# A change to a kernel

A Trainium2 kernel in raw Bass. Each change is traced through the code before it is run; then its result is given, and at the end why.

## The inputs

From the reference program:

~~~python
kernel_name = 'mk_pixart_seq_d1_seqx_r4_5fe24f'
~~~

The reference program's inputs, by name, type and shape:

~~~text
x: float32 [16, 256, 256]
cond_1024: float32 [16, 256]
ctx_1024: float32 [16, 256, 256]
L0_xcond_W_mod: float32 [256, 1536]
L0_xcond_b_mod: float32 [1536]
L0_xcond_W_qkv: float32 [256, 768]
L0_xcond_b_qkv: float32 [768]
L0_xcond_W_proj: float32 [256, 256]
L0_xcond_b_proj: float32 [256]
L0_xcond_W_qc: float32 [256, 256]
L0_xcond_b_qc: float32 [256]
L0_xcond_W_kvc: float32 [256, 512]
L0_xcond_b_kvc: float32 [512]
L0_xcond_W_cproj: float32 [256, 256]
L0_xcond_b_cproj: float32 [256]
L0_xcond_W_mlp1: float32 [256, 1024]
L0_xcond_b_mlp1: float32 [1024]
L0_xcond_W_mlp2: float32 [1024, 256]
L0_xcond_b_mlp2: float32 [256]
~~~

## The kernel

This version passes the check below. Parts that the changes do not touch are left out, as marked.

~~~python
import concourse.bass as bass
from concourse import mybir
from contextlib import ExitStack
fp32 = mybir.dt.float32
f32r = mybir.dt.float32r
ALU = mybir.AluOpType
ACT = mybir.ActivationFunctionType
AXIS = mybir.AxisListType
B, N, H, NH, MLP = 16, 256, 256, 16, 1024
HD = H // NH
CB = H // 128
NB = N // 128
FB = MLP // 128
PAIRS = NH // 2
EPS = 1e-6
SCALE = HD ** -0.5
HI, LO = 0, 1
NSCAN, NPV, NBANK = 2, 2, 2
FIRST, LAST = -1, B + 2
SP_PLAN = {
    "A": [("gate_a", 0, 1), ("gate_m", -3, 4), ("max_y1", -2, 8), ("x_in", 2, 9), ("k_x", 1, 10), ("q_y0", -1, 12),
          ("max_x0", 0, 13), ("q_x", 1, 15), ("q_y1", -1, 15)],
    "B": [("max_x1", 0, 0), ("c_in", 1, 1), ("max_y0", -1, 4), ("k_y", 0, 4), ("out", -3, 4)],
}
PE_PLAN = {
    "A": [("up0a", -3, 0), ("up1a", -3, 0), ("up0b", -3, 0), ("up1b", -3, 0), ("pv_x3", -1, 1), ("max_y1", -2, 1),
          ("v_xa", 0, 2), ("v_xb", 0, 2), ("T_x", 1, 3), ("up2a", -3, 3), ("up2b", -3, 5), ("out_xa", -1, 5),
          ("out_xb", -1, 5), ("k_xa", 1, 7), ("k_xb", 1, 7), ("up3a", -3, 7), ("up3b", -3, 7), ("pv_y0", -2, 7),
          ("T_y", -1, 8), ("max_x0", 0, 9), ("pv_y1", -2, 9), ("q_ya", -1, 9), ("q_yb", -1, 9), ("q_xa", 1, 12),
          ("q_xb", 1, 13), ("pv_y2", -2, 14)],
    "B": [("pv_y3", -2, 0), ("max_x1", 0, 0), ("v_ya", -1, 1), ("v_yb", -1, 1), ("down0a", -3, 1), ("down0b", -3, 3),
          ("T_c", 0, 3), ("out_ya", -2, 5), ("out_yb", -2, 5), ("pv_x0", 0, 5), ("k_ya", 0, 7), ("k_yb", 0, 7),
          ("max_y0", -1, 8), ("pv_x1", 0, 8), ("T_m", -2, 10), ("down1a", -3, 12), ("down1b", -3, 14),
          ("pv_x2", 0, 14)],
}
ACT_PLAN = {
    "A": [("up0", -3, 0), ("up1", -3, 0), ("max_y1", -2, 2), ("v_x", 0, 2), ("T_x", 1, 3), ("up2", -3, 5),
          ("k_x", 1, 6), ("up3", -3, 7), ("T_y", -1, 7), ("q_y", -1, 9), ("max_x0", 0, 9), ("q_x", 1, 13)],
    "B": [("max_x1", 0, 0), ("v_y", -1, 2), ("T_c", 0, 3), ("k_y", 0, 7), ("max_y0", -1, 8), ("T_m", -2, 12)],
}
DVE_PLAN = {
    "A": [("pt_x1", -1, 0), ("pn_x1", -1, 1), ("po_x1", -1, 3), ("stats_c", 0, 4), ("out_x", -1, 5),
          ("stats_y", -1, 5), ("norm_y", -1, 7), ("k_x", 1, 7), ("T_y", -1, 8), ("pt_y0", -2, 8), ("q_y", -1, 10),
          ("pn_y0", -2, 15), ("q_x", 1, 15), ("po_y0", -2, 15)],
    "B": [("pt_y1", -2, 1), ("pn_y1", -2, 1), ("po_y1", -2, 3), ("down0", -3, 3), ("T_c", 0, 4), ("out_y", -2, 5),
          ("stats_m", -2, 5), ("k_y", 0, 8), ("pt_x0", 0, 10), ("pn_x0", 0, 12), ("down1", -3, 13),
          ("stats_x", 2, 15), ("po_x0", 0, 15)],
}
POOL_PLAN = {
    "A": [("gate", -1, 0), ("norm_x", 1, 3), ("T_x", 1, 4), ("x2_bias", -3, 4), ("x_bias", 0, 5), ("root_y", -1, 15)],
    "B": [("norm_c", 0, 0), ("sum0", -3, 6), ("norm_m", -2, 6), ("T_m", -2, 10), ("sum1", -3, 11),
          ("x1_bias", -1, 13)],
}
BANKED = {"up0", "up1", "up2", "up3", "max_x0", "max_x1", "max_y0", "max_y1", "out_x", "out_y", "T_c", "T_y", "T_x",
          "T_m", "k_x", "q_x", "k_y", "q_y", "v_x", "v_y", "down0", "down1"}
HALVED = BANKED - {"T_c", "T_y", "T_x", "T_m", "max_x0", "max_x1", "max_y0", "max_y1"}
def within(b):
    return 0 <= b < B
def counts():
    use, scans, scores, groups, n = {}, {}, {}, {}, [0, 0, 0, 0]
    filled = []
    for t in range(FIRST, LAST + 1):
        for letter, scan, attend in (("A", ("x", t), ("y", t - 2)), ("B", ("y", t - 1), ("x", t))):
            if within(scan[1]):
                scans[scan] = n[1]
                n[1] += NH
            if within(attend[1]):
                scores[attend] = n[2]
                n[2] += NH
            for name, shift, _ in PE_PLAN[letter]:
                if not within(t + shift):
                    continue
                stage = name[:-1] if name[:-1] in HALVED else name
                if stage in BANKED and name[-1] != "b":
                    use[stage, t + shift] = n[0]
                    n[0] += 1
                if stage in BANKED and name[-1] != "a":
                    filled.append(use[stage, t + shift])
                if name[:2] == "pv":
                    assert n[3] == scores[name[3], t + shift] // 4 + int(name[4])
                    groups[name, t + shift] = n[3]
                    n[3] += 1
    assert filled == list(range(n[0]))
    return use, scans, scores, groups
USE, SCANS, SCORES, GROUPS = counts()
USER = {n: stage for stage, n in USE.items()}
def build(nc, x, ctx_in, cond, bias, rows_in, bv_rows, wm1, wm2, wqk, wvx, wqc, wkvc, wo, wup, wdown, out):
    def head_of(half, g, j):
        return (2 * (2 * half + g) + j // 2) + PAIRS * (j % 2)
    def wait(eng, sem, value):
        if value > 0:
            eng.wait_ge(sem, value)
    es = ExitStack()
    with es:
        def sb(name, shape, dt=fp32):
            return es.enter_context(nc.sbuf_tensor(name, shape, dt))
        def sem(name):
            return es.enter_context(nc.semaphore(name))
        def dram(name, shape, dt=fp32):
            return nc.dram_tensor(name, shape, dt, kind="Internal").ap()
        W = sb("W", [128, 2, 5120], f32r)
        def weight(start, blocks, cols):
            return [W[:, part, start:start + blocks * cols].rearrange("p (c n) -> p c n", c=blocks)
                    for part in (HI, LO)]
        w_qk = weight(0, CB, 2 * H)
        w_v = weight(1024, CB, H)
        w_qc = weight(1536, CB, H)
        w_kvc = weight(2048, CB, 2 * H)
        w_up = weight(3072, CB, MLP)
        w_down = sb("w_down", [128, FB, H])
        w_out = {s: sb(f"w_out_{s}", [128, 2, H]) for s in "xy"}
        w_gated = sb("w_gated", [128, 2, H])
        QS = {"x": [sb(f"QS_x{i}", [128, PAIRS, N], f32r) for i in range(2)],
              "y": [sb("QS_y", [128, PAIRS, N], f32r)] * 2}
        KS = {s: [sb(f"KS_{s}{i}", [128, PAIRS, N], f32r) for i in range(2)] for s in "xy"}
        SQ = {s: sb(f"SQ_{s}", [128, 2, 2, N], f32r) for s in "xy"}
        SK = sb("SK", [128, 2, 2, N], f32r)
        V = {s: sb(f"V_{s}", [128, NB, NH, 32]) for s in "xy"}
        P = sb("P", [128, 8, NB, N])
        xT = {k: sb(f"xT_{k}", [128, 2, CB, N], f32r) for k in "xyc"}
        xT["m"] = xT["y"]
        xn = {k: sb(f"xn_{k}", [128, NB, H]) for k in "xy"}
        xn["c"], xn["m"] = xn["x"], xn["y"]
        xm = sb("xm", [128, CB, N])
        HH = sb("HH", [128, FB, N])
        x_in = [sb(f"x_in{i}", [128, NB, H]) for i in range(2)]
        c_in = sb("c_in", [128, NB, H])
        x_bias = sb("x_bias", [128, NB, H])
        x1 = sb("x1", [128, NB, H])
        x1_bias = sb("x1_bias", [128, NB, H])
        x2 = sb("x2", [128, NB, H])
        x2_bias = sb("x2_bias", [128, NB, H])
        y = sb("y", [128, NB, H])
        PT = sb("PT", [128, 2, 8, 32])
        PN = sb("PN", [128, 8, 2, HD])
        OT = sb("OT", [128, 2, N])
        rsum = sb("rsum", [128, 2, 8])
        MX = {s: sb(f"MX_{s}", [128, 2, NB, 2, PAIRS // 2], f32r) for s in "xy"}
        MT = [sb(f"MT{i}", [PAIRS, N], f32r) for i in range(2)]
# ... lines 140 to 145 left out
        ident = sb("ident", [128, 128])
        bias_cols = sb("bias_cols", [128, 28])
        bc_c = sb("bc_c", [128, H])
        gate_a = sb("gate_a", [128, 2, H])
        gate_m = sb("gate_m", [128, 2, H])
        silu = sb("silu", [128, 4, CB * B])
        mod_all = sb("mod_all", [128, B, 8])
        bv = sb("bv", [128, 2, 2, B])
        flat_P = P[:, :, :, :].rearrange("p a b c -> p (a b c)")
        raw_m1 = flat_P[:, 0:1024].rearrange("p (c n) -> p c n", c=CB)
        raw_m2 = flat_P[:, 1024:3072].rearrange("p (c n) -> p c n", c=CB)
        raw_qk = flat_P[:, 3072:4096]
        flat_V = V["y"][:, :, :, :].rearrange("p a h d -> p (a h d)")
        raw_v, raw_qc, raw_kvc = flat_V[:, 0:512], flat_V[:, 512:1024], flat_P[:, 0:1024]
        raw_up = HH[:, :, :].rearrange("p a b -> p (a b)")
        rows = HH[0:B, 0:5, :]
        d_gate = dram("d_gate", (B, 4 * H))
        d_c = dram("d_c", (1, H))
        scan_bank = [es.enter_context(nc.psum_tensor(f"scan{i}", [128, 512], fp32)) for i in range(NSCAN)]
        score_bank = [es.enter_context(nc.psum_tensor(f"score{i}", [128, 512], fp32)) for i in range(2)]
        pv_bank = [es.enter_context(nc.psum_tensor(f"pv{i}", [128, 512], fp32)) for i in range(NPV)]
        bank = [es.enter_context(nc.psum_tensor(f"bank{i}", [128, 512], fp32)) for i in range(NBANK)]
        s_ident = sem("s_ident")
        s_ones = sem("s_ones")
        s_cond = sem("s_cond")
        s_bias = sem("s_bias")
        s_rows = sem("s_rows")
        s_wm = [sem(f"s_wm{i}") for i in range(2)]
        s_raw = [sem(f"s_raw{i}") for i in range(5)]
        s_wout = sem("s_wout")
        s_wdown = sem("s_wdown")
        s_whi = sem("s_whi")
        s_wlo = sem("s_wlo")
        s_exp0 = sem("s_exp0")
        s_silu = sem("s_silu")
        s_mod = sem("s_mod")
        s_modC = sem("s_modC")
        s_rowsC = sem("s_rowsC")
        s_gateD = sem("s_gateD")
        s_bc = sem("s_bc")
        s_x, s_c = [sem(f"s_x_in{i}") for i in range(2)], sem("s_c")
        s_gate_a, s_gate_m = sem("s_gate_a"), sem("s_gate_m")
        s_out = sem("s_out")
        s_load = {k: sem(f"s_load_{k}") for k in ("q_x", "k_x", "q_y0", "q_y1", "k_y")}
        s_row = {s: [sem(f"s_row_{s}{i}") for i in range(2)] for s in "xy"}
        s_full = sem("s_full")
        s_hi = {k: sem(f"s_hi_{k}") for k in ("T_y", "T_c", "q_x", "k_x", "q_y", "k_y")}
        s_lo = {k: sem(f"s_lo_{k}") for k in ("q_x", "k_x", "q_y", "k_y")}
        s_xm = {k: sem(f"s_xm_{k}") for k in "xm"}
        s_xT_hi = {k: sem(f"s_xT_hi_{k}") for k in "xm"}
        s_xT = {k: sem(f"s_xT_{k}") for k in "xycm"}
        s_V = {s: sem(f"s_V_{s}") for s in "xy"}
        s_MT = {s: [sem(f"s_MT_{s}{i}") for i in range(2)] for s in "xy"}
        s_HH = sem("s_HH")
        s_scan_full, s_scan_done = sem("s_scan_full"), sem("s_scan_done")
        s_score_full, s_exp = sem("s_score_full"), sem("s_exp")
        s_pv, s_pt, s_rc, s_pn, s_OT = sem("s_pv"), sem("s_pt"), sem("s_rc"), sem("s_pn"), sem("s_OT")
        s_stats = {k: sem(f"s_stats_{k}") for k in "xycm"}
        s_mv = {k: sem(f"s_mv_{k}") for k in "xycm"}
        s_ve = {k: sem(f"s_ve_{k}") for k in "xycm"}
        s_rstd = {k: sem(f"s_rstd_{k}") for k in "xycm"}
        s_xn = {k: sem(f"s_xn_{k}") for k in "xycm"}
        s_x_bias, s_x1, s_x1_bias, s_x2, s_x2_bias = (sem(n) for n in ("s_x_bias", "s_x1", "s_x1_bias", "s_x2",
                                                                      "s_x2_bias"))
        s_gated = sem("s_gated")
        s_y = [sem(f"s_y{a}") for a in range(NB)]
        s_sum = [sem(f"s_sum{a}") for a in range(NB)]
        block = es.enter_context(nc.Block())
        MODC, QXC, KXC, QYC, KYC, MLPC = 0, 12, 14, 16, 18, 20
        PARTS = ((HI, HI), (HI, LO), (LO, HI))
        RAW = ((raw_qk, 0), (raw_v, 1024), (raw_qc, 1536), (raw_kvc, 2048), (raw_up, 3072))
        LOADS = 6 * 16
        def full(eng, name, b):
            n = USE[name, b]
            eng.wait_ge(s_full, n + 1)
            return bank[n % NBANK]
        def emptied(name, b):
            kind, s = name[:2], name[2:]
            if kind == "up":
                return s_HH, FB // 2 * b + int(s) + 1
            if kind == "ma":
                return s_MT[name[4]][int(name[5])], b + 1
            if kind == "do":
                return s_y[int(name[4])], b + 1
            return {"T_x": s_xm["x"], "T_m": s_xm["m"], "T_y": s_xT["y"], "T_c": s_xT["c"], "v_x": s_V["x"],
                    "v_y": s_V["y"], "out_x": s_x1, "out_y": s_x2, **s_lo}[name], b + 1
        def run(plan, letter, t, slot, tasks):
            for s in range(NH):
                slot(s)
                for name, shift, at in plan[letter]:
                    if at == s and within(t + shift):
                        tasks[name](t + shift)
        def half_index(s, b, half):
            return GROUPS[f"pv_{s}{2 * half}", b] // 2
        @block.sync
        def _(sp):
            sp.dma_start(x_in[0][:, :, :], x[0].rearrange("(a p) c -> p a c", p=128)).then_inc(s_x[0], 16)
            sp.dma_start(bias_cols[:, :], bias).then_inc(s_bias, 16)
            sp.dma_start(raw_qk, wqk).then_inc(s_raw[0], 16)
            sp.dma_start(raw_v, wvx).then_inc(s_raw[1], 16)
            sp.dma_start(raw_m2, wm2).then_inc(s_wm[1], 16)
            sp.dma_start(rows, rows_in).then_inc(s_rows, 16)
            for i, s in enumerate("xy"):
                sp.dma_start(w_out[s][:, :, :], wo[i]).then_inc(s_wout, 16)
            sp.dma_start(bv[:, :, :, :], bv_rows).then_inc(s_wout, 16)
            sp.dma_start(c_in[:, :, :], ctx_in[0].rearrange("(a p) c -> p a c", p=128)).then_inc(s_c, 16)
            sp.dma_start(raw_qc, wqc).then_inc(s_raw[2], 16)
            sp.wait_ge(s_mod, 1)
            sp.dma_start(raw_kvc, wkvc).then_inc(s_raw[3], 16)
# ... lines 255 to 267 left out
            def half_stack(half, b):
# ... lines 269 to 272 left out
                for c, part in enumerate((HI, HI, LO)):
                    if half == 0 and part == LO:
                        sp.wait_ge(s_lo["q_y"], b + 1)
                    for par in range(2):
# ... lines 277 to 280 left out
            def maxima(s, half, b):
                sp.wait_ge(s_MT[s][half], b + 1)
                sp.dma_start(QS[s][b % 2][3 * HD:3 * HD + 65:64, 4 * half:4 * half + 4, :].bitcast(fp32),
                             MT[half][:, :].bitcast(fp32)).then_inc(s_row[s][half], 16)
            def load_gate_a(b):
                if b > 0:
                    sp.wait_ge(s_gated, b)
                    sp.wait_ge(s_x_bias, b)
                sp.dma_start(gate_a[:, :, :], d_gate[b:b + 1, 0:2 * H].rearrange("a (k n) -> a k n", k=2)
                             .to_broadcast([128, 2, H])).then_inc(s_gate_a, 16)
            def load_gate_m(b):
                if b > 0:
                    sp.wait_ge(s_y[1], b)
                    sp.wait_ge(s_x2_bias, b)
                sp.dma_start(gate_m[:, :, :], d_gate[b:b + 1, 2 * H:4 * H].rearrange("a (k n) -> a k n", k=2)
                             .to_broadcast([128, 2, H])).then_inc(s_gate_m, 16)
            def load_x(b):
                if b == 0:
                    return
                if b >= 2:
                    sp.wait_ge(s_x_bias, b - 1)
                    sp.wait_ge(s_xn["x"], b - 1)
                sp.dma_start(x_in[b % 2][:, :, :], x[b].rearrange("(a p) c -> p a c", p=128)).then_inc(s_x[b % 2], 16)
            def load_c(b):
                if b == 0:
                    return
                sp.wait_ge(s_xn["c"], b)
                sp.dma_start(c_in[:, :, :], ctx_in[b].rearrange("(a p) c -> p a c", p=128)).then_inc(s_c, 16)
            def store(b):
                for a in range(NB):
                    sp.wait_ge(s_sum[a], b + 1)
                sp.dma_start(out[b].rearrange("(a p) c -> p a c", p=128), y[:, :, :]).then_inc(s_out, 16)
# ... lines 313 to 321 left out
            for t in range(FIRST, LAST + 1):
                if t == 0:
                    sp.dma_start(w_down[:, :, :], wdown).then_inc(s_wdown, 16)
                    sp.wait_ge(s_rowsC, 2)
                    sp.dma_start(d_gate.rearrange("b (k n) -> b k n", k=4), rows[:, 0:4, :]).then_inc(s_gateD, 16)
                    sp.dma_start(d_c.rearrange("a (k n) -> a k n", k=1), rows[0:1, 4:5, :]).then_inc(s_gateD, 16)
                    sp.wait_ge(s_gateD, 32)
                    sp.dma_start(raw_up, wup).then_inc(s_raw[4], 16)
# ... lines 330 to 335 left out
        def _(pool):
# ... lines 337 to 343 left out
            def root(k, b):
                pool.wait_ge(s_mv[k], b + 1)
                nc.gpsimd.tensor_tensor(var_eps[k][:, :], mv[k][:, :, 1], eps[:, :], ALU.add).then_inc(s_ve[k], 1)
                pool.wait_ge(s_ve[k], b + 1)
                nc.gpsimd.tensor_tensor(rstd[k][:, :], var_eps[k][:, :], minus_half[:, :],
                                        ALU.pow).then_inc(s_rstd[k], 1)
# ... lines 350 to 362 left out
            def split(k, b):
                pool.wait_ge(s_xm[k], b + 1)
                if k == "x":
                    wait(pool, s_V["x"], b)
                else:
                    pool.wait_ge(s_lo["q_y"], min(b + 2, B))
                nc.gpsimd.tensor_copy(xT[k][:, HI, :, :], xm[:, :, :]).then_inc(s_xT_hi[k], 1)
                pool.wait_ge(s_xT_hi[k], b + 1)
                nc.gpsimd.tensor_tensor(xT[k][:, LO, :, :], xm[:, :, :], xT[k][:, HI, :, :].bitcast(fp32),
                                        ALU.subtract).then_inc(s_xT[k], 1)
            def gate(b):
                if b == 0:
                    pool.wait_ge(s_wout, 16 * 3)
                pool.wait_ge(s_gate_a, 16 * (b + 1))
                wait(pool, s_x1, b)
                nc.gpsimd.tensor_tensor(w_gated[:, :, :], w_out["x"][:, :, :],
                                        gate_a[:, 0:1, :].to_broadcast([128, 2, H]), ALU.mult).then_inc(s_gated, 1)
            def biased_x(b):
                pool.wait_ge(s_gate_a, 16 * (b + 1))
                pool.wait_ge(s_x[b % 2], 16 * (b // 2 + 1))
                wait(pool, s_x1, b)
                nc.gpsimd.tensor_tensor(x_bias[:, :, :], x_in[b % 2][:, :, :],
                                        gate_a[:, 1:2, :].to_broadcast([128, NB, H]), ALU.add).then_inc(s_x_bias, 1)
            def biased_x1(b):
                if b == 0:
                    pool.wait_ge(s_bc, 16)
                pool.wait_ge(s_x1, b + 1)
                wait(pool, s_x2, b)
                nc.gpsimd.tensor_tensor(x1_bias[:, :, :], x1[:, :, :],
                                        bc_c[:, :].unsqueeze(1).to_broadcast([128, NB, H]),
                                        ALU.add).then_inc(s_x1_bias, 1)
            def biased_x2(b):
                pool.wait_ge(s_gate_m, 16 * (b + 1))
                pool.wait_ge(s_x2, b + 1)
                for a in range(NB):
                    wait(pool, s_sum[a], b)
                nc.gpsimd.tensor_tensor(x2_bias[:, :, :], x2[:, :, :],
                                        gate_m[:, 1:2, :].to_broadcast([128, NB, H]), ALU.add).then_inc(s_x2_bias, 1)
            def total(a, b):
                pool.wait_ge(s_y[a], b + 1)
                pool.wait_ge(s_x2_bias, b + 1)
                nc.gpsimd.tensor_tensor(y[:, a, :], y[:, a, :], x2_bias[:, a, :], ALU.add).then_inc(s_sum[a], 1)
            tasks = {
# ... lines 406 to 408 left out
                "norm_m": lambda b: norm("m", x2, b),
                "T_x": lambda b: split("x", b),
                "T_m": lambda b: split("m", b),
                "gate": gate, "x_bias": biased_x, "x1_bias": biased_x1, "x2_bias": biased_x2,
                "sum0": lambda b: total(0, b), "sum1": lambda b: total(1, b),
            }
            for t in range(FIRST, LAST + 1):
                run(POOL_PLAN, "A", t, lambda s: None, tasks)
                run(POOL_PLAN, "B", t, lambda s: None, tasks)
                if t == -1:
                    nc.gpsimd.memset(V["x"][:, :, :, :], 1.0).then_inc(s_ones, 1)
                    nc.gpsimd.memset(KS["x"][1][:, :, :].bitcast(fp32), 1.0)
                    pool.wait_ge(s_wlo, 3)
                    nc.gpsimd.memset(V["y"][:, :, :, :], 1.0)
                    for i in range(2):
                        last = nc.gpsimd.memset(KS["y"][i][:, :, :].bitcast(fp32), 1.0)
                    last.then_inc(s_ones, 1)
        @block.tensor
        def _(pe):
            def modulation(part, to, blocks, raw):
                for k, blk in enumerate(blocks):
                    for c in range(CB):
                        last = nc.tensor.matmul(to[:, k * B:(k + 1) * B], raw[:, c, blk * 128:(blk + 1) * 128],
                                                silu[:, 3, c * B:(c + 1) * B], start=(c == 0), stop=(c == CB - 1))
                last.then_inc(s_mod, 1)
            def gates():
                pe.wait_ge(s_modC, 1)
                for i, c0 in enumerate((0, 3 * H)):
                    for c in range(CB):
                        nc.tensor.matmul(score_bank[0][0:B, i * H:(i + 1) * H], silu[:, 3, c * B:(c + 1) * B],
                                         raw_m2[:, c, c0:c0 + H], start=(c == 0), stop=(c == CB - 1))
                pe.wait_ge(s_wout, 16 * 3)
                for i, s in enumerate("xy"):
                    for half in range(2):
                        last = nc.tensor.matmul(pv_bank[0][0:B, i * H:(i + 1) * H], bv[:, i, half, :],
                                                w_out[s][:, half, :], start=(half == 0), stop=(half == 1))
                last.then_inc(s_mod, 1)
            def take(name, b):
                n = USE[name, b]
                if n >= NBANK:
                    pe.wait_ge(*emptied(*USER[n - NBANK]))
                return bank[n % NBANK]
            def transposes(name, k, b):
                pe.wait_ge(s_xn[k], b + 1)
                to = take(name, b)
                for c in range(CB):
                    for a in range(NB):
                        last = nc.tensor.transpose(to[:, c * N + a * 128:c * N + (a + 1) * 128],
                                                   xn[k][:, a, c * 128:(c + 1) * 128], ident[:, :])
                last.then_inc(s_full, 1)
            def halves(name, f):
                def first(b):
                    f(b, 0, take(name, b))
                def second(b):
                    f(b, 1, bank[USE[name, b] % NBANK]).then_inc(s_full, 1)
                return {name + "a": first, name + "b": second}
            def columns(w, k, blk, b, i, to):
                pe.wait_ge(s_xT[k], b + 1)
                n = 0
                for c in range(CB):
                    for p, q in PARTS:
                        last = nc.tensor.matmul(to[:, i * N:(i + 1) * N],
                                                w[p][:, c, (blk + i) * 128:(blk + i + 1) * 128],
                                                xT[k][:, q, c, :], start=(n == 0), stop=(n == 3 * CB - 1))
                        n += 1
                return last
            def values(w, c0, k, b, a, to):
                n = 0
                for c in range(CB):
                    for p, q in PARTS:
                        last = nc.tensor.matmul(to[:, a * H:(a + 1) * H], xT[k][:, p, c, a * 128:(a + 1) * 128],
                                                w[q][:, c, c0:c0 + H], start=(n == 0), stop=(n == 3 * CB - 1))
                        n += 1
                return last
            def maxima(s, half, b):
                pe.wait_ge(s_scan_done, SCANS[s, b] + PAIRS * (half + 1))
                to = take(f"max_{s}{half}", b)
                for a in range(NB):
                    last = nc.tensor.transpose(to[0:PAIRS, a * 128:(a + 1) * 128],
                                               MX[s][:, half, a, :, :].rearrange("p b c -> p (b c)").bitcast(fp32),
                                               ident[:, :])
                last.then_inc(s_full, 1)
            def outputs(s, b, a, to):
                if s == "x":
                    pe.wait_ge(s_gated, b + 1)
                pe.wait_ge(s_OT, half_index(s, b, 1) + 1)
                w = w_gated if s == "x" else w_out["y"]
                for half in range(2):
                    last = nc.tensor.matmul(to[:, a * H:(a + 1) * H], OT[:, half, a * 128:(a + 1) * 128],
                                            w[:, half, :], start=(half == 0), stop=(half == 1))
                return last
            def down(a, b, part, to):
                if b == 0:
                    pe.wait_ge(s_wdown, 16)
                pe.wait_ge(s_HH, FB // 2 * (b + 1))
                for c in range(part * FB // 2, (part + 1) * FB // 2):
                    last = nc.tensor.matmul(to[:, 0:H], HH[:, c, a * 128:(a + 1) * 128], w_down[:, c, :],
                                            start=(c == 0), stop=(c == FB - 1))
                return last
            def weighted(s, grp, b):
                half, g = divmod(grp, 2)
                pe.wait_ge(s_exp, SCORES[s, b] + 4 * grp + 4)
                if grp == 0:
                    pe.wait_ge(s_V[s], b + 1)
                if g == 0:
                    wait(pe, s_pt, half_index(s, b, half) - NPV + 1)
                for kb in range(NB):
                    for j in range(4):
                        last = nc.tensor.matmul(
                            pv_bank[half % NPV][32 * j:32 * j + 32, g * N:(g + 1) * N],
                            V[s][:, kb, head_of(half, g, j), :],
                            P[:, (4 * grp + j) % 8, kb, :], start=(kb == 0), stop=(kb == NB - 1))
                last.then_inc(s_pv, 1)
            tasks = {
                **{f"pv_{s}{g}": lambda b, s=s, g=g: weighted(s, g, b) for s in "xy" for g in range(4)},
                **{f"max_{s}{h}": lambda b, s=s, h=h: maxima(s, h, b) for s in "xy" for h in range(2)},
                **{f"T_{k}": lambda b, k=k: transposes(f"T_{k}", k, b) for k in "xycm"},
                **halves("up0", lambda b, i, to: columns(w_up, "m", 0, b, i, to)),
                **halves("up1", lambda b, i, to: columns(w_up, "m", 2, b, i, to)),
                **halves("up2", lambda b, i, to: columns(w_up, "m", 4, b, i, to)),
                **halves("up3", lambda b, i, to: columns(w_up, "m", 6, b, i, to)),
                **halves("q_x", lambda b, i, to: columns(w_qk, "x", 0, b, i, to)),
                **halves("k_x", lambda b, i, to: columns(w_qk, "x", 2, b, i, to)),
                **halves("q_y", lambda b, i, to: columns(w_qc, "y", 0, b, i, to)),
                **halves("k_y", lambda b, i, to: columns(w_kvc, "c", 0, b, i, to)),
                **halves("v_x", lambda b, i, to: values(w_v, 0, "x", b, i, to)),
                **halves("v_y", lambda b, i, to: values(w_kvc, H, "c", b, i, to)),
                **halves("out_x", lambda b, i, to: outputs("x", b, i, to)),
                **halves("out_y", lambda b, i, to: outputs("y", b, i, to)),
                **halves("down0", lambda b, i, to: down(0, b, i, to)),
                **halves("down1", lambda b, i, to: down(1, b, i, to)),
            }
            def section(letter, t, s1, b1, s2, b2):
                scans, scores = SCANS.get((s1, b1)), SCORES.get((s2, b2))
                def slot(s):
                    p, par = divmod(s, 2)
                    if scans is not None and s == 0:
                        pe.wait_ge(s_load["k_" + s1], LOADS * (b1 + 1))
                    if scans is not None and s1 == "x" and s == 0:
                        pe.wait_ge(s_load["q_x"], LOADS * (b1 + 1))
                    if scans is not None and s1 == "y" and s % PAIRS == 0:
                        pe.wait_ge(s_load[f"q_y{s // PAIRS}"], LOADS * (b1 + 1))
                    if scores is not None and s % PAIRS == 0:
                        pe.wait_ge(s_row[s2][s // PAIRS], 16 * (b2 + 1))
                    for i in range(NB):
                        if scans is not None:
                            n, row = scans + s, 64 * (1 - par)
                            if i == 0:
                                wait(pe, s_scan_done, n - NSCAN + 1)
                            scanned = nc.tensor.matmul(
                                scan_bank[n % NSCAN][:, i * N:(i + 1) * N],
                                QS[s1][b1 % 2][row:row + 3 * HD, p, i * 128:(i + 1) * 128],
                                KS[s1][b1 % 2][row:row + 3 * HD, p, :], start=True, stop=True)
                            if i == NB - 1:
                                scanned.then_inc(s_scan_full, 1)
                        if scores is not None:
                            row = 64 * par
                            if i == 0:
                                wait(pe, s_exp, scores + s - 1)
                            scored = nc.tensor.matmul(
                                score_bank[s % 2][:, i * N:(i + 1) * N],
                                KS[s2][b2 % 2][row:row + 3 * HD + 1, p, i * 128:(i + 1) * 128],
                                QS[s2][b2 % 2][row:row + 3 * HD + 1, p, :], start=True, stop=True)
                            if i == NB - 1:
                                scored.then_inc(s_score_full, 1)
                run(PE_PLAN, letter, t, slot, tasks)
            pe.wait_ge(s_ident, 1)
            pe.wait_ge(s_wm[0], 16)
            pe.wait_ge(s_silu, 4)
            modulation(0, score_bank[0], (0, 1, 2, 3), raw_m1)
            for t in range(FIRST, LAST + 1):
                if t == -1:
                    pe.wait_ge(s_wlo, 1)
                if t == 0:
                    pe.wait_ge(s_wlo, 4)
                if t == 3:
                    pe.wait_ge(s_wlo, 5)
                section("A", t, "x", t, "y", t - 2)
                if t == 0:
                    pe.wait_ge(s_rowsC, 1)
                section("B", t, "y", t - 1, "x", t)
                if t == -1:
                    pe.wait_ge(s_wm[1], 16)
                    modulation(1, score_bank[1], (2, 3, 4, 5), raw_m2)
                    gates()
        @block.scalar
        def _(act):
# ... lines 596 to 599 left out
            def split_weight(i):
                src, start = RAW[i]
                act.wait_ge(s_raw[i], 16)
                dst = W[:, HI, start:start + src.shape[1]]
                nc.scalar.activation(dst, src, ACT.Copy).then_inc(s_whi, 1)
            def copied(name, k, b):
                if k == "y":
                    wait(act, s_HH, FB // 2 * (b - 1))
                else:
                    wait(act, s_V["y"], b)
                src = full(act, name, b)
                nc.scalar.activation(xT[k][:, HI, :, :].rearrange("p c n -> p (c n)"), src[:, :],
                                     ACT.Copy).then_inc(s_hi[name], 1)
            def modulated(name, k, col, b):
                if k == "x":
                    wait(act, s_xT["m"], b - 3)
                else:
                    act.wait_ge(s_xT["x"], min(b + 4, B))
                src = full(act, name, b)
                for c in range(CB):
                    last = nc.scalar.activation(xm[:, c, :], src[:, c * N:(c + 1) * N], ACT.Identity,
                                                bias=mod_all[:, b, col + c:col + c + 1],
                                                scale=mod_all[:, b, col + 2 + c:col + 3 + c])
                last.then_inc(s_xm[k], 1)
            def projected(name, dst, col, b):
                if name == "k_x":
                    wait(act, s_load["k_y"], LOADS * (b - 1))
# ... lines 627 to 634 left out
                for i in range(2):
                    last = nc.scalar.activation(dst[:, HI, i, :], src[:, i * N:(i + 1) * N], ACT.Identity,
                                                bias=bias_cols[:, col + i:col + i + 1])
                last.then_inc(s_hi[name], 1)
            def up(u, b):
                src = full(act, f"up{u}", b)
                for i in range(2):
                    col = MLPC + 2 * u + i
                    last = nc.scalar.activation(HH[:, 2 * u + i, :], src[:, i * N:(i + 1) * N],
                                                ACT.Gelu_apprx_tanh, bias=bias_cols[:, col:col + 1])
                last.then_inc(s_HH, 1)
            def values(s, b):
                if b == 0:
                    act.wait_ge(s_ones, 4 if s == "x" else 5)
                if b > 0:
                    act.wait_ge(s_pv, GROUPS[f"pv_{s}3", b - 1] + 1)
                src = full(act, f"v_{s}", b)
                nc.scalar.activation(V[s][:, :, :, 0:HD],
                                     src[:, :].rearrange("p (a h d) -> p a h d", a=NB, d=HD), ACT.Copy)\
                    .then_inc(s_V[s], 1)
            def maxima(s, half, b):
                if s == "x":
                    wait(act, s_row["y"][half], 16 * (b - 1))
                else:
                    act.wait_ge(s_row["x"][half], 16 * min(b + 2, B))
                src = full(act, f"max_{s}{half}", b)
                nc.scalar.activation(MT[half][:, :], src[0:PAIRS, 0:N], ACT.Copy).then_inc(s_MT[s][half], 1)
            tasks = {
# ... lines 663 to 665 left out
                "T_c": lambda b: copied("T_c", "c", b),
                "T_x": lambda b: modulated("T_x", "x", 0, b),
                "T_m": lambda b: modulated("T_m", "m", 4, b),
                "q_y": lambda b: projected("q_y", SQ["y"], QYC, b),
# ... lines 670 to 675 left out
            def section(letter, t, s2, b2):
                scores = SCORES.get((s2, b2))
                def slot(s):
                    if scores is None:
                        return
                    n = scores + s
                    act.wait_ge(s_score_full, n + 1)
                    if s % 4 == 0:
                        wait(act, s_pv, n // 4 - 1)
                    nc.scalar.activation(P[:, s % 8, :, :].rearrange("p a n -> p (a n)"), score_bank[s % 2][:, :],
                                         ACT.Exp, scale=SCALE).then_inc(s_exp, 1)
                run(ACT_PLAN, letter, t, slot, tasks)
# ... lines 688 to 705 left out
        def _(dve):
# ... lines 707 to 723 left out
            def norm_y(b):
                dve.wait_ge(s_rstd["y"], b + 1)
                wait(dve, s_xm["m"], b - 1)
                for a in range(NB):
                    last = nc.vector.tensor_scalar(xn["y"][:, a, :], x1[:, a, :], mv["y"][:, a, 0:1],
                                                   rstd["y"][:, a:a + 1], ALU.subtract, ALU.mult)
                last.then_inc(s_xn["y"], 1)
            def split_copied(name, k, b):
                src = full(dve, name, b)
                dve.wait_ge(s_hi[name], b + 1)
                nc.vector.tensor_tensor(xT[k][:, LO, :, :].rearrange("p c n -> p (c n)"), src[:, :],
                                        xT[k][:, HI, :, :].rearrange("p c n -> p (c n)").bitcast(fp32),
                                        ALU.subtract).then_inc(s_xT[k], 1)
            def projected(name, dst, col, b):
                src = full(dve, name, b)
                dve.wait_ge(s_hi[name], b + 1)
                for i in range(2):
                    last = nc.vector.scalar_tensor_tensor(
                        out=dst[:, LO, i, :], in0=src[:, i * N:(i + 1) * N], scalar=bias_cols[:, col + i:col + i + 1],
                        in1=dst[:, HI, i, :].bitcast(fp32), op0=ALU.add, op1=ALU.subtract)
                last.then_inc(s_lo[name], 1)
            def turned(s, half, b):
                m = half_index(s, b, half)
                dve.wait_ge(s_pv, 2 * m + 2)
                nc.vector.transpose(PT[:, :, :, :].rearrange("p a b c -> p (a b c)"), pv_bank[half % NPV][:, :])\
                    .then_inc(s_pt, 1)
            def normed(s, half, b):
                m = half_index(s, b, half)
                dve.wait_ge(s_pt, m + 1)
                nc.vector.reciprocal(rsum[:, :, :], PT[:, :, :, HD]).then_inc(s_rc, 1)
                dve.wait_ge(s_rc, m + 1)
                nc.vector.tensor_tensor(PN[:, :, :, :].rearrange("p b a d -> p a b d"), PT[:, :, :, 0:HD],
                                        rsum[:, :, :].unsqueeze(3).to_broadcast([128, 2, 8, HD]),
                                        ALU.mult).then_inc(s_pn, 1)
            def returned(s, half, b):
                m = half_index(s, b, half)
                if s == "x" and b >= 2:
                    dve.wait_ge(s_full, USE["out_y", b - 2] + 1)
                if s == "y" and b + 1 < B:
                    dve.wait_ge(s_full, USE["out_x", b + 1] + 1)
                dve.wait_ge(s_pn, m + 1)
                nc.vector.transpose(OT[:, half, :], PN[:, :, :, :].rearrange("p a b c -> p (a b c)"))\
                    .then_inc(s_OT, 1)
            def out_x(b):
                dve.wait_ge(s_x_bias, b + 1)
                wait(dve, s_x1_bias, b)
                wait(dve, s_xn["y"], b)
                src = full(dve, "out_x", b)
                nc.vector.tensor_tensor(x1[:, :, :].rearrange("p a c -> p (a c)"), src[:, :],
                                        x_bias[:, :, :].rearrange("p a c -> p (a c)"), ALU.add).then_inc(s_x1, 1)
            def out_y(b):
                dve.wait_ge(s_x1_bias, b + 1)
                wait(dve, s_x2_bias, b)
                wait(dve, s_xn["m"], b)
                src = full(dve, "out_y", b)
                nc.vector.tensor_tensor(x2[:, :, :].rearrange("p a c -> p (a c)"), src[:, :],
                                        x1_bias[:, :, :].rearrange("p a c -> p (a c)"), ALU.add).then_inc(s_x2, 1)
            def down(a, b):
                if a == 0:
                    wait(dve, s_out, 16 * b)
                    dve.wait_ge(s_gate_m, 16 * (b + 1))
                src = full(dve, f"down{a}", b)
                nc.vector.tensor_tensor(y[:, a, :], src[:, 0:H], gate_m[:, 0, :], ALU.mult).then_inc(s_y[a], 1)
# ... lines 787 to 805 left out
            def section(letter, t, s1, b1):
                scans = SCANS.get((s1, b1))
                def slot(s):
                    if scans is None:
                        return
                    p, par = s // 2, 1 - s % 2
                    half, p = divmod(p, PAIRS // 2)
                    n = scans + s
                    dve.wait_ge(s_scan_full, n + 1)
                    nc.vector.tensor_reduce(MX[s1][:, half, :, par, p],
                                            scan_bank[n % NSCAN][:, :].rearrange("p (a n) -> p a n", a=NB),
                                            AXIS.X, ALU.max, negate=True).then_inc(s_scan_done, 1)
                run(DVE_PLAN, letter, t, slot, tasks)
            def split_weight(i):
                src, start = RAW[i]
                cols = slice(start, start + src.shape[1])
                dve.wait_ge(s_whi, i + 1)
                nc.vector.tensor_tensor(W[:, LO, cols], src,
                                        W[:, HI, cols].bitcast(fp32), ALU.subtract).then_inc(s_wlo, 1)
            def modulation(part, src):
                dve.wait_ge(s_mod, part + 1)
                for k in range(4):
                    blk = 6 * part + k
                    last = nc.vector.tensor_scalar(mod_all[:, :, 4 * part + k], src[:, k * B:(k + 1) * B],
                                                   bias_cols[:, blk:blk + 1], float(k // 2), ALU.add, ALU.add)
                last.then_inc(s_modC, 1)
            def gates():
                dve.wait_ge(s_mod, 3)
                dve.wait_ge(s_rows, 16)
                nc.vector.tensor_tensor(rows[:, 0, :], score_bank[0][0:B, 0:H], rows[:, 0, :], ALU.add)
                nc.vector.tensor_tensor(rows[:, 2, :], score_bank[0][0:B, H:2 * H], rows[:, 2, :], ALU.add)
                nc.vector.tensor_tensor(rows[:, 1, :], pv_bank[0][0:B, 0:H], rows[:, 1, :], ALU.add)
                nc.vector.tensor_tensor(rows[:, 4, :], pv_bank[0][0:B, H:2 * H], rows[:, 4, :], ALU.add)\
                    .then_inc(s_rowsC, 1)
                dve.wait_ge(s_rowsC, 1)
                nc.vector.tensor_tensor(rows[:, 1, :], rows[:, 1, :], rows[:, 0, :], ALU.mult)
                nc.vector.tensor_tensor(rows[:, 3, :], rows[:, 3, :], rows[:, 2, :], ALU.mult).then_inc(s_rowsC, 1)
            dve.wait_ge(s_exp0, 1)
            nc.vector.tensor_scalar_add(silu[:, 2, :], silu[:, 1, :], 1.0).then_inc(s_silu, 1)
# ... lines 845 to 863 left out
def kernel(**inputs):
# ... lines 865 to 867 left out
    def of(name):
        return np.asarray(inputs["L0_xcond_" + name], dtype=np.float32)
    def folded(w):
        return w.reshape(-1, 128, w.shape[-1]).transpose(1, 0, 2)
    def by_channel(w):
        return w.reshape(*w.shape[:-1], 2, PAIRS, HD).swapaxes(-1, -2).reshape(w.shape)
    def by_half(w):
        return w.reshape(*w.shape[:-1], 2, 2, PAIRS // 2, HD).swapaxes(-1, -2).reshape(w.shape)
    def by_tile(rows):
        out = np.zeros((128, 2, rows.shape[-1]), np.float32)
        for half in range(2):
            for g in range(2):
                for j in range(4):
                    head = (2 * (2 * half + g) + j // 2) + PAIRS * (j % 2)
                    out[32 * j + HD * g:32 * j + HD * (g + 1), half] = rows[head * HD:(head + 1) * HD]
        return out
    W_mod, b_mod, W_qkv, b_qkv = of("W_mod"), of("b_mod"), of("W_qkv"), of("b_qkv")
    W_qc, b_qc, W_kvc, b_kvc = of("W_qc"), of("b_qc"), of("W_kvc"), of("b_kvc")
    cols = np.concatenate([b_mod, by_channel(b_qkv[:H]), by_channel(b_qkv[H:2 * H]), by_half(b_qc),
                           by_channel(b_kvc[:H]), of("b_mlp1")]).reshape(-1, 128).T
    rows = np.stack([b_mod[2 * H:3 * H], of("b_proj"), b_mod[5 * H:], of("b_mlp2"), of("b_cproj")])
    bv = np.stack([by_tile(b_qkv[2 * H:, None])[:, :, 0], by_tile(b_kvc[H:, None])[:, :, 0]], axis=1)
    laid = {
        "x": np.asarray(inputs["x"]),
        "ctx": np.asarray(inputs["ctx_1024"]),
        "cond": np.asarray(inputs["cond_1024"]).T.reshape(CB, 128, B).transpose(1, 0, 2).reshape(128, CB * B),
        "bias": cols,
        "rows": np.broadcast_to(rows, (B, 5, H)),
        "bv": np.broadcast_to(bv[:, :, :, None], (128, 2, 2, B)),
        "wm1": folded(W_mod[:, :2 * H]),
# ... lines 898 to 908 left out
    for name, a in laid.items():
        a = np.ascontiguousarray(a, dtype=np.float32)
        arrays["in_" + name] = a
        args.append(nc.dram_tensor("in_" + name, a.shape, mybir.dt.from_np(a.dtype), kind="ExternalInput").ap())
    args.append(nc.dram_tensor("out_x", (B, N, H), fp32, kind="ExternalOutput").ap())
    build(nc, *args)
    r = run_bass_kernel_spmd(nc, [arrays], core_ids=[0])
    return r.results[0]["out_x"]
~~~

## The check

Each version is built for the chip and then run in the instruction-level simulator with its race detector on. The run must end, and the outputs must be finite and agree with the reference within bounds. A version can fail by a data race, a semaphore race, a deadlock, NaN or inf, wrong values, a read of memory that it has not written, or a refusal by the build. The simulator fills memory that was never written with NaN and refuses most reads of bytes that still belong to an earlier tile.

## Change 1, to the kernel above

~~~diff
--- before.py
+++ after.py
@@ -15,7 +15,7 @@
 EPS = 1e-6
 SCALE = HD ** -0.5
 HI, LO = 0, 1
-NSCAN, NPV, NBANK = 2, 2, 2
+NSCAN, NPV, NBANK = 2, 1, 3
 FIRST, LAST = -1, B + 2
 SP_PLAN = {
     "A": [("gate_a", 0, 1), ("gate_m", -3, 4), ("max_y1", -2, 8), ("x_in", 2, 9), ("k_x", 1, 10), ("q_y0", -1, 12),
@@ -23,9 +23,9 @@
     "B": [("max_x1", 0, 0), ("c_in", 1, 1), ("max_y0", -1, 4), ("k_y", 0, 4), ("out", -3, 4)],
 }
 PE_PLAN = {
-    "A": [("up0a", -3, 0), ("up1a", -3, 0), ("up0b", -3, 0), ("up1b", -3, 0), ("pv_x3", -1, 1), ("max_y1", -2, 1),
-          ("v_xa", 0, 2), ("v_xb", 0, 2), ("T_x", 1, 3), ("up2a", -3, 3), ("up2b", -3, 5), ("out_xa", -1, 5),
-          ("out_xb", -1, 5), ("k_xa", 1, 7), ("k_xb", 1, 7), ("up3a", -3, 7), ("up3b", -3, 7), ("pv_y0", -2, 7),
+    "A": [("up0a", -3, 0), ("up0b", -3, 1), ("pv_x3", -1, 1), ("max_y1", -2, 1),
+          ("v_xa", 0, 2), ("v_xb", 0, 2), ("T_x", 1, 3), ("up2a", -3, 3), ("up2b", -3, 4), ("out_xa", -1, 5),
+          ("out_xb", -1, 5), ("k_xa", 1, 7), ("k_xb", 1, 7), ("pv_y0", -2, 7),
           ("T_y", -1, 8), ("max_x0", 0, 9), ("pv_y1", -2, 9), ("q_ya", -1, 9), ("q_yb", -1, 9), ("q_xa", 1, 12),
           ("q_xb", 1, 13), ("pv_y2", -2, 14)],
     "B": [("pv_y3", -2, 0), ("max_x1", 0, 0), ("v_ya", -1, 1), ("v_yb", -1, 1), ("down0a", -3, 1), ("down0b", -3, 3),
@@ -53,6 +53,7 @@
 }
 BANKED = {"up0", "up1", "up2", "up3", "max_x0", "max_x1", "max_y0", "max_y1", "out_x", "out_y", "T_c", "T_y", "T_x",
           "T_m", "k_x", "q_x", "k_y", "q_y", "v_x", "v_y", "down0", "down1"}
+DUET = {"up0": ("up0", "up1"), "up2": ("up2", "up3")}
 HALVED = BANKED - {"T_c", "T_y", "T_x", "T_m", "max_x0", "max_x1", "max_y0", "max_y1"}
 def within(b):
     return 0 <= b < B
@@ -71,11 +72,12 @@
                 if not within(t + shift):
                     continue
                 stage = name[:-1] if name[:-1] in HALVED else name
-                if stage in BANKED and name[-1] != "b":
-                    use[stage, t + shift] = n[0]
-                    n[0] += 1
-                if stage in BANKED and name[-1] != "a":
-                    filled.append(use[stage, t + shift])
+                for stage in DUET.get(stage, (stage,)):
+                    if stage in BANKED and name[-1] != "b":
+                        use[stage, t + shift] = n[0]
+                        n[0] += 1
+                    if stage in BANKED and name[-1] != "a":
+                        filled.append(use[stage, t + shift])
                 if name[:2] == "pv":
                     assert n[3] == scores[name[3], t + shift] // 4 + int(name[4])
                     groups[name, t + shift] = n[3]
@@ -472,6 +474,31 @@
                                                 xT[k][:, q, c, :], start=(n == 0), stop=(n == 3 * CB - 1))
                         n += 1
                 return last
+            def duet(name, w, k, blk):
+                first, second = DUET[name]
+                def rows(to, start, lo, b, opens):
+                    n = 0
+                    for i in range(2):
+                        for c in range(CB):
+                            for p, q in PARTS:
+                                col = (start + i) * 128
+                                yield nc.tensor.matmul(to[:, i * N:(i + 1) * N], w[p][lo:lo + 64, c, col:col + 128],
+                                                       xT[k][lo:lo + 64, q, c, :], start=opens and n == 0,
+                                                       stop=not opens and n % (3 * CB) == 3 * CB - 1,
+                                                       skip_group_check=True)
+                                n += 1
+                def begin(b):
+                    pe.wait_ge(s_xT[k], b + 1)
+                    to = [take(first, b), take(second, b)]
+                    for _ in zip(rows(to[0], blk, 0, b, True), rows(to[1], blk + 2, 64, b, True)):
+                        pass
+                def end(b):
+                    to = [bank[USE[first, b] % NBANK], bank[USE[second, b] % NBANK]]
+                    for last in zip(rows(to[0], blk, 64, b, False), rows(to[1], blk + 2, 0, b, False)):
+                        pass
+                    last[0].then_inc(s_full, 1)
+                    last[1].then_inc(s_full, 1)
+                return {name + "a": begin, name + "b": end}
             def values(w, c0, k, b, a, to):
                 n = 0
                 for c in range(CB):
@@ -523,10 +550,8 @@
                 **{f"pv_{s}{g}": lambda b, s=s, g=g: weighted(s, g, b) for s in "xy" for g in range(4)},
                 **{f"max_{s}{h}": lambda b, s=s, h=h: maxima(s, h, b) for s in "xy" for h in range(2)},
                 **{f"T_{k}": lambda b, k=k: transposes(f"T_{k}", k, b) for k in "xycm"},
-                **halves("up0", lambda b, i, to: columns(w_up, "m", 0, b, i, to)),
-                **halves("up1", lambda b, i, to: columns(w_up, "m", 2, b, i, to)),
-                **halves("up2", lambda b, i, to: columns(w_up, "m", 4, b, i, to)),
-                **halves("up3", lambda b, i, to: columns(w_up, "m", 6, b, i, to)),
+                **duet("up0", w_up, "m", 0),
+                **duet("up2", w_up, "m", 4),
                 **halves("q_x", lambda b, i, to: columns(w_qk, "x", 0, b, i, to)),
                 **halves("k_x", lambda b, i, to: columns(w_qk, "x", 2, b, i, to)),
                 **halves("q_y", lambda b, i, to: columns(w_qc, "y", 0, b, i, to)),
~~~

### Trace

1. Hunks in order.
   - `NSCAN, NPV, NBANK = 2, 1, 3`: PSUM banks become scan 2, score 2, pv 1, bank 3.
   - `PE_PLAN["A"]`: `up1a/b` and `up3a/b` go; `up0b` moves to slot 1 and `up2b` to slot 4.
   - `DUET` and `counts()`: one plan entry now takes two uses and fills two.
   - `duet`: 64-row matmuls on `w_up` and `xT["m"]`, two banks, two `s_full` increments.
   - `tasks`: four `halves` entries become two `duet` entries.

2. Space. 2+2+1+3 = 8 banks of 2 KiB, exactly the PSUM of a partition. SBUF is unchanged.

3. Does a single pv bank get overwritten before it is read? `wait(pe, s_pt, half_index(s, b, half) - NPV + 1)` becomes a wait for `m`, and `turned` increments `s_pt` once per half. The m-th half is therefore written only after all m earlier halves are transposed. `half % NPV` is 0 on both engines. The transpose for m waits `2 * m + 2`, so both groups are in. `gates` also uses `pv_bank[0]`, but the first pv use is `pv_x0` in B of t=0, and PE waits `s_rowsC >= 1` before that section. This closes by those waits.

4. Can those stricter waits cycle with DVE?
   - `pv_y0` (A7) needs `pt_x1` (DVE A0), which needs `pv_x3` (PE A1).
   - `pv_y2` (A14) needs `pt_y0` (DVE A8), which needs `pv_y1` (PE A9). PE slot 9 needs only the scan of slot 7 reduced, and `max_x0` needs scans 0..7.
   - `pv_x0` (B5) needs `pt_y1` (DVE B1), fed by `pv_y3` (B0).
   - `pv_x2` (B14) needs `pt_x0` (DVE B10), fed by `pv_x1` (B8).
   
   No producer sits behind its consumer.

5. Bank numbering. For `up0a`, `stage` is `up0`, and the loop gives `up0` n and `up1` n+1. `up0b` appends both. No banked entry lies between `up0a` and `up0b`, nor between `up2a` (slot 3, after `T_x`) and `up2b` (slot 4). `assert filled == list(range(n[0]))` holds. `last[0]` then `last[1]` increment `s_full` in that order, and the Trainium skill's page "TensorE: Matmul & The Clock Gate" states that matmuls complete in program order, so n+1 and n+2 mean the right banks.

6. Bank waits, steady trip. Uses in A relative to `up0`: up0 0, up1 1, max_y1 2, v_x 3, T_x 4, up2 5, up3 6, out_x 7, k_x 8, T_y 9, max_x0 10, q_y 11, q_x 12. Then B: max_x1 13, v_y 14, down0 15, T_c 16, out_y 17, k_y 18, max_y0 19, T_m 20, down1 21. Each waits for the use three earlier.
   - ACT drains `k_x` (slot 6) before `up3` (slot 7), while PE fills up3 first. `k_x` needs only up2 (ACT slot 5) emptied, and up3 is not required until T_y (9, PE slot 8). At PE slot 7 the score wait covers exps 0..5, already done while ACT blocks on `k_x`. No cycle.
   - up2 needs max_y1, and up3 needs v_x; both are ACT slot 2. v_x waits `pv_x3`, at PE slot 1.
   - ACT slot 0 blocks on up0 and up1 until PE slot 1. PE slot 1's score needs only earlier exps, and its scan only the earlier section's reductions.
   - up0, up1 and max_y1 need the preceding max_y0, T_m and down1, emptied by ACT B8, ACT B12 and DVE B13, with `down1b` at PE B14.
   - down0 needs `q_x` (DVE A15), k_y needs down0 (DVE B3), T_m needs out_y (DVE B5), down1 needs k_y (DVE B8).

7. First and last trips. At t=-1: T_x 0, k_x 1, q_x 2, no waits. At t=0 v_x 3 waits on T_x, T_x 4 on k_x, k_x 5 on q_x, all earlier. At t=18 only up0..up3 run in A: up3 waits on up0, which ACT drains after `up0b`. down0 waits up1, down1 waits up2. These close.

8. Arithmetic of `duet`. `begin` on the first bank covers rows 0..63, `end` rows 64..127; the second bank does the reverse. Each covers both `i`, both `c` and three `PARTS`: 12 matmuls per phase per bank. `w[p]` meets `xT[k][..., q, c, :]` as in `columns`. Only n=0 of `begin` has `start`, clearing a whole bank over all four quadrants since M=128. At i=1 the bits of columns 256..511 are clear, so that matmul overwrites, then later ones add. `end` never starts, so it adds. This is the idiom the skill's PSUM page allows. `stop` falls at n=5 and n=11 of `end`. The sum is complete.

9. Operands and lifetime. Both operands start at partition 0 or 64 with 64 rows, f32r, N=256; each output is within one bank. `begin` waits `s_xT["m"]`. `w_up` is ready by `pe.wait_ge(s_wlo, 5)` at t=3, the first up trip. `xT["m"]` shares `xT["y"]`; `copied` for T_y waits `s_HH >= 4*(b-1)`, and with b=t-1 that covers all ups of batch t-3. ACT still drains up0, up1, up2, up3 in that order, so `FB // 2 * b + int(s) + 1` is right. HH's next write follows the earlier `down1b` by PE order.

10. Can two row tiles write one bank at once? Inside a phase the `zip` alternates bank and row half together: (first, 0), (second, 64). Different row tiles always hit different banks. At the phase change the first bank goes from rows 0..63 to rows 64..127. In a full trip the slot's two scan and two score matmuls lie between. At t=18 `SCANS` and `SCORES` have nothing for A, so the order is (first, 0), (second, 64), (first, 64), (second, 0). The new (first, 64) uses the row half just occupied by an equal-length (second, 64), itself started after (first, 0). With matmuls starting and completing in order, (first, 0) has streamed before it. The PSUM page warns that different row tiles into one bank at the same time collide, and no semaphore guards this change, so the order rests on shared rows and program order.

11. Group check. Partial accumulation across columns is marked `skip_group_check=True` on every such matmul, so the unusual flags are declared.

12. Forecast. No cycle, missing wait or wrong sum was found. The riskiest new access is the first `end` matmul on each bank, closed by in-order matmuls and the equal-length matmul occupying its rows. The remaining doubt is a bank conflict reported there.

Verdict before the run: it passes the check (chance of passing: 70 in 100).

### Result

The version failed with a data race.

~~~text
PsumBankConflict: PSUM bank conflict (core 0): PE WRITE(bank1) and the earlier PE WRITE(bank1) both use PSUM bank 6, partitions 0-31, and nothing orders them: the earlier instruction is PE instruction #745 and engine PE is only synchronized with PE instructions through #718. PSUM collision: two Tensor Engine matmuls from different row tiles (stationary operands at SBUF partitions 0 and 64, tiling mode 64x128) write the same PSUM bank quadrant (partitions 0-127 and 0-127) without ordering. The PE array runs different row tiles of one tiling mode concurrently; on trn2 this is NRT error 1004 (PSUM_COLLISION) at 4 or more fp32 columns per matmul and silently wrong sums at 1-2 columns.
Prior Instruction I-3090 :  PE Matmult out=[dt.float32@bank1_set+256:[[512, 128], [1, 256]]] in=[dt.float32r@xT_y_set+256:[[1024, 64], [1, 256]], dt.float32r@W_set+9344:[[10240, 64], [1, 128]]] start_tensor_calc=False stop_tensor_calc=False tile_size=(64, 128) tile_position=(0, 0) 
Current Instruction I-3098 :  PE Matmult out=[dt.float32@bank1_set:[[512, 128], [1, 256]]] in=[dt.float32r@xT_y_set+65536:[[1024, 64], [1, 256]], dt.float32r@W_set+658432:[[10240, 64], [1, 128]]] start_tensor_calc=False stop_tensor_calc=False tile_size=(64, 128) tile_position=(64, 0) 
~~~

## Trying a fix

The message names two TensorE writes to bank1. The prior one, #745, writes +256 from `W_set+9344`: LO, c=1, i=1, rows 0..63, the last matmul of `begin` on `first`. The current one reads `xT_y_set+65536` and `W_set+658432`: rows 64..127, HI, c=0, column 3072, the first matmul of `end` for `up0`. PE is synchronized with its own instructions only through #718, so queue order alone separates the two row tiles. The line that sets this off is the first `rows` call in `end`, which moves `to[0]` to row 64; the second call moves `to[1]` to row 0 likewise. A repair can make `end` wait for the completion of `begin` on both banks. The shared `duet` covers `up0` and `up2` and keeps the paired row tiles.

~~~diff
--- before.py
+++ after.py
@@ -200,4 +200,5 @@
         s_MT = {s: [sem(f"s_MT_{s}{i}") for i in range(2)] for s in "xy"}
         s_HH = sem("s_HH")
+        s_duet = sem("s_duet")
         s_scan_full, s_scan_done = sem("s_scan_full"), sem("s_scan_done")
         s_score_full, s_exp = sem("s_score_full"), sem("s_exp")
@@ -491,7 +492,10 @@
                     pe.wait_ge(s_xT[k], b + 1)
                     to = [take(first, b), take(second, b)]
-                    for _ in zip(rows(to[0], blk, 0, b, True), rows(to[1], blk + 2, 64, b, True)):
+                    for last in zip(rows(to[0], blk, 0, b, True), rows(to[1], blk + 2, 64, b, True)):
                         pass
+                    last[0].then_inc(s_duet, 1)
+                    last[1].then_inc(s_duet, 1)
                 def end(b):
+                    pe.wait_ge(s_duet, 2 * (2 * b + int(name[2]) // 2 + 1))
                     to = [bank[USE[first, b] % NBANK], bank[USE[second, b] % NBANK]]
                     for last in zip(rows(to[0], blk, 64, b, False), rows(to[1], blk + 2, 0, b, False)):
~~~

The last `begin` matmul on each bank now increments `s_duet`, and `end` waits for 4b+2 in `up0` or 4b+4 in `up2`, exactly the increments issued so far. All of them precede the wait on PE, so no cycle arises, and later increments follow the wait. Both bank handovers are ordered. One semaphore is added. The remaining risk is a later fault in the three-bank rotation or in the accumulation flags, which the stopped run could have hidden. Chance of passing: 86 in 100.

The patched version passed the check.

The run confirms that both bank handovers are now ordered and that the three-bank rotation and the accumulation sum hold in the simulator; the patched version was not run on a chip. The patch cures the fault. It rules out any overlap between the tail of `begin` and the head of `end`, and keeps the paired row tiles and the 2, 1, 3 bank split. No other printed place needs mending.

## Why change 1 failed

The rule is in the message and in the Trainium skill's PSUM page: row tiles of one mode may run together, and software must order their writes to one bank. Before the change `columns` used all 128 rows in both halves, so each bank was filled from a single row tile and queue order was enough.

Chip harm is unclear. The message predicts the collision error, and simultaneous collisions are measured. Yet the skill's matmul page says matmuls start and complete in order, and some intervening matmuls occupy row tile 64. Actual overlap was not run.

The trace in hindsight. Step 10 asked the right question, at the right place, and closed it wrongly: "the order rests on shared rows and program order". It even recorded that "no semaphore guards this change". Start and completion order was taken to exclude simultaneous PSUM writes, and equal matmul length was used as a timing argument. The cited PSUM warning leaves the ordering of different row tiles to software. The scans and scores in between wait on earlier `s_scan_done` and `s_exp` values, so they prove nothing about `begin`'s last matmuls. Step 12 repeated the closure, while naming a bank conflict as the remaining doubt.

The printed `lo` arguments, 0 then 64 on `to[0]` and the reverse on `to[1]`, with no wait in `end`, showed the fault.

The bank counts of steps 5 to 7, recounted, hold, as does the sum in step 8; the patched version passed with them unchanged.

To carry over. When matmuls from different row tiles of one tiling mode write the same PSUM bank and quadrant, in one accumulation or not, look for a completion wait or an explicit drain wherever the writes pass from one row tile to another. Program order on the Tensor Engine does not satisfy that rule.
